# A change to a kernel

A Trainium2 kernel in raw Bass. Each change is traced through the code before it is run; then its result is given, and at the end why.

## The inputs

The reference program's inputs, by name, type and shape:

~~~text
L0_attn_x: float32 [1, 1024, 256]
L0_attn_Wq: float32 [256, 256]
L0_attn_Wk: float32 [64, 256]
L0_attn_Wv: float32 [64, 256]
L0_attn_Wo: float32 [256, 256]
L0_ffn_w_gate: float32 [256, 8]
L0_ffn_w1: float32 [8, 256, 512]
L0_ffn_w3: float32 [8, 256, 512]
L0_ffn_w2: float32 [8, 512, 256]
L1_attn_in_proj_w: float32 [10272, 256]
L1_attn_conv_w: float32 [6144, 1, 4]
L1_attn_conv_b: float32 [6144]
L1_attn_dt_bias: float32 [32]
L1_attn_A_log: float32 [32]
L1_attn_D: float32 [32]
L1_attn_norm_w: float32 [4096]
L1_attn_out_proj_w: float32 [256, 4096]
L1_ffn_w_gate: float32 [256, 1024]
L1_ffn_w_up: float32 [256, 1024]
L1_ffn_w_down: float32 [1024, 256]
~~~

## The kernel

This version passes the check below. Parts that the changes do not touch are left out, as marked.

~~~python
from contextlib import ExitStack
import concourse.bass as bass
from concourse import mybir
F32 = mybir.dt.float32
F32R = mybir.dt.float32r
BF16 = mybir.dt.bfloat16
U32 = mybir.dt.uint32
I32 = mybir.dt.int32
ALU = mybir.AluOpType
ACT = mybir.ActivationFunctionType
AX_X = mybir.AxisListType.X
P = 128
D = 256
S = 1024
TT = S // P
KD = D // P
BANK = 512
LN_EPS = 1e-5
class Space:
    def __init__(self, nc, ctx, prefix):
        self.nc, self.ctx, self.prefix, self.sems = nc, ctx, prefix, []
    def sb(self, name, shape, dt=F32):
        return self.ctx.enter_context(self.nc.sbuf_tensor(f"{self.prefix}_{name}", shape, dt))
    def ps(self, name, shape, dt=F32):
        return self.ctx.enter_context(self.nc.psum_tensor(f"{self.prefix}_{name}", shape, dt))
    def sem(self, name):
        self.sems.append(self.ctx.enter_context(self.nc.semaphore(f"{self.prefix}_{name}")))
        return self.sems[-1]
# ... lines 29 to 47 left out
        last = nc.vector.bn_stats(stats[:, t, :], x[:, t, :])
    return last
class LayerNorm:
    def __init__(self, sp, stats, banks, keep_f32=True, parts=None):
        self.banks = banks
        self.stats = stats
# ... lines 54 to 56 left out
        self.eps = sp.sb("ln_eps", [P, 1])
# ... lines 58 to 68 left out
    PAIRS = TT // 2
# ... lines 70 to 76 left out
        for half in range(2):
# ... lines 78 to 92 left out
        for half in range(2):
# ... lines 94 to 118 left out
EXPERTS = 8
# ... lines 120 to 128 left out
def moe_layer(nc, xres, stats, ident, route, w_gate, w1, w3, w2, rows, sums, pool_dma, tag):
    with ExitStack() as ctx:
        sp = Space(nc, ctx, tag)
# ... lines 132 to 134 left out
        eps = sp.sb("eps", [P, 1])
# ... lines 136 to 151 left out
        more = sp.sb("more_than", [P, EXPERTS, EXPERTS])
        count = sp.sb("items_of", [P, EXPERTS])
        upto = sp.sb("items_up_to", [P, EXPERTS])
        before = sp.sb("items_before", [P, EXPERTS])
# ... lines 156 to 179 left out
        out_ps = [sp.ps(f"out{b}", [P, BANK]) for b in range(2)]
# ... lines 181 to 234 left out
        def _(dve):
            step = 0
            def then(ins):
                nonlocal step
                step += 1
                ins.then_inc(q["router"], 1)
                dve.wait_ge(q["router"], step)
# ... lines 242 to 329 left out
            def weigh(i):
                b = i % 2
                dve.wait_ge(q["out_done"], i + 1)
                if i == 0:
                    dve.wait_ge(q["slot_w_done"], 1)
                if i >= 2:
                    dve.wait_ge(summed, 16 * (i - 1))
                nc.vector.tensor_scalar(y[b][:], out_ps[b][:, 0:D], slot_w[:, i:i + 1], None, ALU.mult).then_inc(q["y_done"], 1)
# ... lines 338 to 498 left out
def attention_layer(nc, xres, stats, ident, cos_t, sin_t, w_qkv, w_o, tag):
    with ExitStack() as ctx:
        sp = Space(nc, ctx, tag)
# ... lines 502 to 529 left out
        turn_ps = sp.ps("turn", [P, 4, P])
# ... lines 531 to 534 left out
        wh, wl = sp.sem("w_hi_done"), sp.sem("w_lo_done")
# ... lines 536 to 546 left out
        fin = sp.sem("added")
# ... lines 548 to 953 left out
def sparse_ffn_layer(nc, xres, stats, ident, w_gate, w_up, w_down, tag, is_last=False):
    with ExitStack() as ctx:
        sp = Space(nc, ctx, tag)
# ... lines 957 to 959 left out
        eps = sp.sb("eps", [P, 1])
# ... lines 961 to 984 left out
        out_ps = sp.ps("out", [P, D])
        w_parts = (("gate", 0), ("up", 0), ("gate", 1), ("up", 1), ("down", 0))
        loaded = {(n, c): sp.sem(f"{n}{c}_loaded") for n, c in w_parts}
        w_hi_done = sp.sem("w_hi_done")
        w_lo_done = {n: sp.sem(f"w_{n}_lo_done") for n in w_names}
        eps_done, mv_done, std_done, rstd_done = (sp.sem(n) for n in ("eps_done", "mv_done", "std_done", "rstd_done"))
        xn_done, x_turned, x_hi_done, x_lo_done = (sp.sem(n) for n in ("xn_done", "x_turned", "x_hi_done", "x_lo_done"))
        gate_done, up_done, silu_done, h_done = (sp.sem(n) for n in ("gate_done", "up_done", "silu_done", "h_done"))
        mag_done, sparse, steps = sp.sem("mag_done"), sp.sem("sparse"), sp.sem("sparsify_steps")
        h_turned, hT_hi_done, hT_lo_done = (sp.sem(n) for n in ("h_turned", "hT_hi_done", "hT_lo_done"))
        out_done, added = sp.sem("out_done"), sp.sem("added")
# ... lines 996 to 1024 left out
        def _(dve):
# ... lines 1026 to 1071 left out
            def add(t):
# ... lines 1073 to 1106 left out
            else:
# ... lines 1108 to 1110 left out
                dve.wait_ge(added, TT)
                token_stats(nc, stats, xres, (TT - 1,))
        @block.scalar
        def _(act):
            def split(n, c):
                act.wait_ge(loaded[n, c], 16)
                nc.scalar.copy(w_hi[n][:, :, part(n, c)], w_raw[n][:, :, part(n, c)]).then_inc(w_hi_done, 1)
            act.wait_ge(mv_done, TT)
            act.wait_ge(eps_done, 1)
            nc.scalar.activation(std[:], mv[:, :, 1], ACT.Sqrt, bias=eps[:]).then_inc(std_done, 1)
            split("gate", 0)
            split("up", 0)
            def x_high(t, b):
                act.wait_ge(x_turned, t + 1)
                nc.scalar.copy(xT_hi[b][:], xT_ps[:]).then_inc(x_hi_done, 1)
            def turned_high(t):
                for c in range(2):
# ... lines 1128 to 1130 left out
                    nc.scalar.copy(hT_hi[:, 4 * c:4 * c + 4, :], hT_ps[c][:]).then_inc(hT_hi_done, 1)
# ... lines 1132 to 1134 left out
            def body(t, b):
                first, last = static(t) and t == 0, static(t) and t == TT - 1
                for c in range(2):
                    act.wait_ge(gate_done, 2 * t + c + 1)
# ... lines 1139 to 1154 left out
        def _(pe):
            def turn_x(t, b):
# ... lines 1157 to 1161 left out
                last.then_inc(x_turned, 1)
            def ups(t, b, c, between=lambda: None):
# ... lines 1164 to 1167 left out
                for n, bank, done in (("gate", gate_ps[c], gate_done), ("up", up_ps[c], up_done)):
                    if static(t) and t == 0:
                        pe.wait_ge(w_lo_done[n], c + 1)
# ... lines 1171 to 1186 left out
            def down(t):
                pe.wait_ge(hT_lo_done, 2 * t + 2)
                if static(t) and t == 0:
                    pe.wait_ge(w_lo_done["down"], 1)
                else:
                    pe.wait_ge(added, t)
# ... lines 1193 to 1208 left out
HM = 32
PD = 128
NS_ = 128
G = 8
IN = HM * PD
# ... lines 1214 to 1216 left out
NORM_HEADS = IN // G // PD
NC = S // P
NORM_EPS = 1e-6
MASKED = -1e30
def conv_scalar(nc, out, ps, w, bias):
    return nc.scalar.activation(out, ps, ACT.Identity, bias=bias, scale=w(TAPS - 1))
# ... lines 1223 to 1225 left out
def mamba_layer(nc, xres, stats, ident, triangle, mask, in_w, conv_w, conv_b, dt_bias, a_log, d_skip, norm_w, out_w, tag):
    with ExitStack() as ctx:
        sp = Space(nc, ctx, tag)
        keep = dict(
            xhi=sp.sb("xnT_hi", [P, KD, S], F32R), xlo=sp.sb("xnT_lo", [P, KD, S], F32R),
            cT=sp.sb("cT", [P, G, S]),
            b_tok=sp.sb("b_tok", [P, G, NC - 1, NS_]),
# ... lines 1233 to 1248 stand in the diff
        dt, ncum, w_conv, b_conv = keep["dt"], keep["ncum"], keep["w_conv"], keep["b_conv"]
        wdt = sp.sb("w_dt", [P, KD, HM])
        wdt_hi = sp.sb("w_dt_hi", [P, KD, HM], F32R)
        wdt_lo = sp.sb("w_dt_lo", [P, KD, HM], F32R)
        bias = sp.sb("dt_bias", [P, HM])
        alog = sp.sb("a_log", [P, HM])
        a = sp.sb("a", [P, HM])
        tri = sp.sb("triangle", [P, P])
        ones = sp.sb("ones", [P, P])
        z = sp.sb("z", [P, NC, HM])
# ... lines 1259 to 1265 stand in the diff
        pre = [sp.sb(f"conv{n}", [P, S]) for n in range(2)]
        bT = [sp.sb(f"bT{b}", [P, S]) for b in range(2)]
        proj_ps = [sp.ps(f"proj{n}", [P, S]) for n in range(2)]
        turn_ps = [sp.ps(f"turn{n}", [P, 4, P]) for n in range(2)]
        cb_ps = [sp.ps(f"cb{n}", [P, 4, P]) for n in range(2)]
        ln = LayerNorm(sp, stats, [turn_ps_flat(t) for t in turn_ps + cb_ps], keep_f32=False, parts=(keep["xhi"], keep["xlo"]))
        small_in, wdt_in, wdt_split = sp.sem("small_in"), sp.sem("w_dt_in"), sp.sem("w_dt_split")
        w_in = [sp.sem(f"w_in{b}") for b in range(2)]
        w_hi_done, w_lo_done = sp.sem("w_hi_done"), sp.sem("w_lo_done")
# ... lines 1275 to 1280 stand in the diff
        ctx.callback(sp.clear_sems)
        block = ctx.enter_context(nc.Block())
        def edge(g):
            return (isinstance(g, int) and g == 0), (isinstance(g, int) and g == G - 1)
        def is_group(g, k):
# ... lines 1286 to 1294 left out
        def _(sync):
            sync.dma_start(wdt[:], in_w[:, DT0:DT0 + HM].rearrange("(k p) n -> p k n", p=P)).then_inc(wdt_in, 16)
# ... lines 1297 to 1299 left out
            for dst, src in small:
                sync.dma_start(dst, src).then_inc(small_in, 16)
# ... lines 1302 to 1304 left out
                    sync.dma_start(w_raw[b][:, :, n, :], src).then_inc(w_in[b], 16)
            load(0, 0)
            load(1, 1)
            load_head(sync, in_w, keep["w_raw"], 0, head_in)
            with sync.Fori(0, G // 2 - 1) as i:
# ... lines 1310 to 1319 stand in the diff
                pool.wait_ge(w_hi_done, g + 1)
                nc.gpsimd.tensor_tensor(w_lo[b][:], w_raw[b][:], f32(w_hi[b][:]), ALU.subtract).then_inc(w_lo_done, 1)
            with pool.Fori(0, G // 2) as i:
                for b in range(2):
                    low(2 * i + b, b)
            pool.wait_ge(head_split, 1)
            nc.gpsimd.tensor_tensor(keep["w_lo"][0][:], keep["w_raw"][:], f32(keep["w_hi"][0][:]),
                                    ALU.subtract).then_inc(head_split, 1)
        @block.vector
        def _(dve):
# ... lines 1330 to 1332 left out
            def then(ins):
                nonlocal n
                n += 1
                ins.then_inc(step, 1)
                dve.wait_ge(step, n)
            def step_sizes():
# ... lines 1339 to 1344 left out
                then(nc.vector.scalar_tensor_tensor(dt[:], z[:], 0.0, z2[:], ALU.max, ALU.add))
                then(nc.vector.scalar_tensor_tensor(adt[:], dt[:], -1.0, a[:].unsqueeze(1).broadcast_to(heads), ALU.mult, ALU.mult))
            def decays():
                dve.wait_ge(cum_mm, 1)
# ... lines 1349 to 1360 stand in the diff
                tile = HM + G * n + g
                for k in (2, 1, 0):
                    dve.wait_ge(first_tap, 2 * g + n + 1) if k == 2 else dve.wait_ge(tapped, 6 * g + 3 * n + 2 - k)
                    conv_tap(nc, pre[n][:], proj_ps[n][:], w(tile), k).then_inc(tapped, 1)
            def body(g, b):
                taps(g, 0)
                if is_group(g, 1):
                    decays()
                taps(g, 1)
# ... lines 1370 to 1376 stand in the diff
            nc.scalar.copy(wdt_hi[:], wdt[:]).then_inc(wdt_split, 1)
            def high(g, b):
                act.wait_ge(w_in[b], 32 * (g // 2 + 1) if isinstance(g, int) else 16 * (g - b) + 32)
                if not isinstance(g, int) or g >= 2:
                    act.wait_ge(projected, 2 * (g - 1))
                nc.scalar.copy(w_hi[b][:], w_raw[b][:]).then_inc(w_hi_done, 1)
            ln.scalar(nc, before_copies=lambda: high(0, 0))
            act.wait_ge(small_in, 7 * 16)
            def step_sizes():
                act.wait_ge(step, 2)
                nc.scalar.activation(z2[:], z2[:], ACT.Exp).then_inc(act_step, 1)
                act.wait_ge(consts, 1)
                act.wait_ge(act_step, 1)
                nc.scalar.activation(a[:], alog[:], ACT.Exp)
                nc.scalar.activation(z2[:], z2[:], ACT.Ln, bias=ones[:, 0:1]).then_inc(act_step, 1)
            def decays():
                act.wait_ge(step, 6)
                nc.scalar.activation(keep["to_end"][:], z2[:], ACT.Exp)
# ... lines 1395 to 1402 stand in the diff
                if not edge(g)[0]:
                    act.wait_ge(silu_done, 2 * g - 1 + n)
                conv_scalar(nc, pre[n][:].unsqueeze(1), proj_ps[n][:].unsqueeze(1), lambda k: w_conv[:, bass.ds(tile, 1), k],
                            b_conv[:, bass.ds(tile, 1)]).then_inc(first_tap, 1)
            def silu(g, b, n):
                act.wait_ge(tapped, 6 * g + 3 * n + 3)
# ... lines 1409 to 1414 left out
                nc.scalar.activation(out, pre[n][:].unsqueeze(1), ACT.Silu).then_inc(silu_done, 1)
            def copy_b(g):
                for half in range(2):
                    act.wait_ge(b_turned, 2 * g + half + 1)
                    c = 4 - half
                    nc.scalar.copy(b_tok[:, bass.ds(g, 1), 4 * half:4 * half + c, :],
                                   turn_ps[half][:, 0:c, :].unsqueeze(1)).then_inc(b_copied, 1)
            def copy_cb(g):
                for half in range(2):
                    act.wait_ge(cb_mm, 2 * g + half + 1)
                    nc.scalar.copy(cb[:, bass.ds(g, 1), 4 * half:4 * half + 4, :], cb_ps[half][:].unsqueeze(1)).then_inc(cb_copied, 1)
# ... lines 1426 to 1445 left out
            nc.scalar.copy(keep["w_hi"][0][:], keep["w_raw"][:]).then_inc(head_split, 1)
# ... lines 1447 to 1449 left out
        def _(pe):
            ln.tensor(nc, ident)
            def project(g, b, n):
                pe.wait_ge(w_lo_done, g + 1)
                pe.wait_ge(tapped, 6 * g - 3 + 3 * n) if not edge(g)[0] else None
# ... lines 1455 to 1462 left out
            def turn_b(g, b):
                pe.wait_ge(silu_done, 2 * g + 1)
                if is_group(g, 1):
                    pe.wait_ge(cumT_done, 2)
# ... lines 1467 to 1491 left out
            def running_sums():
                pe.wait_ge(consts, 1)
                pe.wait_ge(step, 4)
                flat = cb_ps[1][:].rearrange("p c n -> p (c n)")
                rhs = adt[:].rearrange("p c h -> p (c h)")
# ... lines 1497 to 1507 stand in the diff
                project(g, b, 0)
                if is_group(g, 1):
                    running_sums()
                if not first:
# ... lines 1512 to 1520 left out
            turn_b(G - 1, 1)
            products(G - 1, 1)
def load_head(sync, in_w, w_raw, n, loaded):
    for m, col in enumerate((X0, 0)):
        src = in_w[:, bass.ds(col + n * PD, PD)].rearrange("(k p) n -> p k n", p=P)
# ... lines 1526 to 1544 stand in the diff
        states = sp.sb("states", [P, NC - 1, PD])
        v = sp.sb("v", [P, NORM_HEADS + 2, S])
# ... lines 1547 to 1574 stand in the diff
        PAIRS = TT // 2
        OUT_PAIRS = ((0, None), (1, 2), (3, None), (None, None))
        SUMS = NORM_HEADS - 1
        def is_at(n, k):
            return isinstance(n, int) and n == k
        def after(n, k):
            return not isinstance(n, int) or n >= k
        def v_row(j):
            jn = j % NORM_HEADS
            return jn + 2 if jn >= 2 else 2 * (j // NORM_HEADS) + jn
        def heads(eng, body):
            for n in range(G):
                body(n, n, n // NORM_HEADS)
            with eng.Fori(1, HM // G - 1) as i:
                for j in range(G):
                    body(i * G + j, j, i * (G // NORM_HEADS) + j // NORM_HEADS)
            for n in range(HM - G, HM):
# ... lines 1592 to 1598 stand in the diff
                load_head(sync, in_w, w_raw, n, w_in[b])
            def load_out(gw):
                if after(gw, 1):
                    sync.wait_ge(q["out_mm"], PAIRS * gw)
                src = out_w[bass.ds(gw * NORM_HEADS * PD, NORM_HEADS * PD), :].rearrange("(j p) d -> p j d", p=P)
                sync.dma_start(w_out[:], src).then_inc(w_out_in, 16)
# ... lines 1605 to 1635 stand in the diff
            def xend_of(n):
                if after(n, 1):
                    pool.wait_ge(q["state_mm"], n)
                for half in range(2):
                    cs = slice(4 * half, min(4 * half + 4, NC - 1))
                    pool.wait_ge(q["xdt_done"], 2 * n + half + 1)
                    nc.gpsimd.tensor_tensor(xend[:, cs, :], xdt[:, cs, :], to_end[:, cs, bass.ds(n, 1)]
                                            .broadcast_to([P, cs.stop - cs.start, PD]), ALU.mult).then_inc(q["xend_done"], 1)
            def sum_squares(n, j, gw):
                jn = j % NORM_HEADS
                if jn:
                    pool.wait_ge(q["squared"], n + 1)
                    pool.wait_ge(q["summed"], SUMS * gw + jn - 1)
                    nc.gpsimd.tensor_tensor(squares[:], squares[:], gs[j % 2][:], ALU.add).then_inc(q["summed"], 1)
            def scale_out(gw):
                pool.wait_ge(w_out_in, 16 * (gw + 1))
                nc.gpsimd.tensor_tensor(w_out[:], w_out[:], norm_w[:, bass.ds(gw * NORM_HEADS, NORM_HEADS)]
                                        .unsqueeze(2).broadcast_to([P, NORM_HEADS, D]), ALU.mult).then_inc(q["w_out_scaled"], 1)
# ... lines 1654 to 1670 stand in the diff
        def _(dve):
            def w(n):
                return lambda k: w_conv[:, bass.ds(n, 1), k]
            def tap(n, j, k):
                if k == 2:
                    dve.wait_ge(q["first_tap"], n + 1)
                else:
                    dve.wait_ge(q["tapped"], 3 * n + 2 - k)
                conv_tap(nc, xs[j % 2][:], proj_ps[:], w(n), k).then_inc(q["tapped"], 1)
            def scale_x(n):
                for half in range(2):
                    dve.wait_ge(q["x_turned"], 2 * n + half + 1)
                    if after(n, 1):
                        dve.wait_ge(q["state_mm"], n)
                        dve.wait_ge(q["xend_done"], 2 * n)
                    nc.vector.tensor_tensor(xdt[:, 4 * half:4 * half + 4, :], turn_ps[half][:],
                                            dt[:, 4 * half:4 * half + 4, bass.ds(n, 1)].broadcast_to([P, 4, PD]),
                                            ALU.mult).then_inc(q["xdt_done"], 1)
            def weigh(n, g, half):
                cs = slice(4 * half, 4 * half + 4)
                dve.wait_ge(q["decay_done"], 2 * n + half + 1)
                nc.vector.tensor_tensor(decay[:, cs, :], decay[:, cs, :], cb[:, g, cs, :], ALU.mult).then_inc(q["weighed"], 1)
            def scan_state(n, c):
                new = turn_ps[c // 4][:, c % 4, :]
                if c == 0:
                    dve.wait_ge(q["state_mm"], n + 1)
                    if after(n, 1):
                        dve.wait_ge(q["y_mm"], n)
                    nc.vector.tensor_copy(states[:, 0, :], new).then_inc(q["state_done"], 1)
                else:
                    dve.wait_ge(q["state_done"], (NC - 1) * n + c)
# ... lines 1702 to 1712 stand in the diff
                    dve.wait_ge(q["out_mm"], PAIRS * gw)
                nc.vector.tensor_tensor(v[:, v_row(j), :], xs[b][:], gs[b][:], ALU.mult).then_inc(q["v_done"], 1)
            def copy_sums(gw):
                dve.wait_ge(q["norm_mm"], gw + 1)
                if after(gw, 1):
                    dve.wait_ge(q["std_done"], gw)
                nc.vector.tensor_copy(sums[:], turn_ps[1][:, 3, 0:TT]).then_inc(q["sums_done"], 1)
            def norm(gw):
# ... lines 1721 to 1729 stand in the diff
                    last = nc.vector.scalar_tensor_tensor(xres[:, t, :], out[:, m, :], rnorm[:, t:t + 1],
                                                          xres[:, t, :], ALU.mult, ALU.add)
                last.then_inc(q["added"], 1)
            def body(n, j, gw):
# ... lines 1734 to 1756 stand in the diff
            for k in (2, 1, 0):
                tap(0, 0, k)
            scale_x(0)
            for half in range(2):
                weigh(0, 0, half)
# ... lines 1762 to 1764 left out
            for p in range(PAIRS):
                add_out(G - 1, p, tail_ps[p])
                dve.wait_ge(q["added"], PAIRS * (G - 1) + p + 1)
                token_stats(nc, stats, xres, (2 * p, 2 * p + 1))
        @block.scalar
        def _(act):
            def high(n, b):
                act.wait_ge(w_in[b], 32 * ((n + 1) // 2) if isinstance(n, int) else 16 * (n + b))
                if after(n, 2):
                    act.wait_ge(q["gate_projected"], n - 1)
                nc.scalar.copy(w_hi[b][:], w_raw[:]).then_inc(q["w_hi_done"], 1)
            def tap(n, j):
                act.wait_ge(q["x_projected"], n + 1)
                if after(n, 2):
                    act.wait_ge(q["v_done"], n - 1)
                conv_scalar(nc, xs[j % 2][:].unsqueeze(1), proj_ps[:].unsqueeze(1), lambda k: w_conv[:, bass.ds(n, 1), k],
                            b_conv[:, bass.ds(n, 1)]).then_inc(q["first_tap"], 1)
            def x_of(n, j):
                act.wait_ge(q["tapped"], 3 * n + 3)
                nc.scalar.activation(xs[j % 2][:], xs[j % 2][:], ACT.Silu).then_inc(q["x_done"], 1)
            def gate_of(n, j, gw):
                act.wait_ge(q["gate_projected"], n + 1)
                jn2 = (j - 2) % NORM_HEADS
                if after(n, 2):
                    if jn2 == 0:
                        act.wait_ge(q["v_done"], n - 1)
# ... lines 1791 to 1809 stand in the diff
                act.wait_ge(q["v_done"], n + 1)
                if jn == 0 and after(n, 1):
                    act.wait_ge(q["norm_mm"], gw)
                nc.scalar.activation((gs[j % 2] if jn else squares)[:], v[:, v_row(j), :], ACT.Square).then_inc(q["squared"], 1)
            def norm(gw):
                act.wait_ge(q["sums_done"], gw + 1)
                if after(gw, 1):
                    act.wait_ge(q["rnorm_done"], gw)
# ... lines 1818 to 1838 stand in the diff
        @block.tensor
        def _(pe):
            def project(n, j, m):
                b = j % 2
                if m == 0:
                    if after(n, 1):
                        pe.wait_ge(q["w_lo_done"], n)
                    if after(n, 1):
                        pe.wait_ge(q["gate_done"], n)
                else:
                    pe.wait_ge(q["tapped"], 3 * n + 3)
                for half in range(2):
                    cols = slice(half * BANK, (half + 1) * BANK)
                    for k in range(KD):
# ... lines 1853 to 1869 stand in the diff
                    pe.wait_ge(q["sums_done"], gw)
                if after(n, 1):
                    pe.wait_ge(q["state_done"], (NC - 1) * n)
                for half in range(2):
# ... lines 1874 to 1876 left out
                    last.then_inc(q["x_turned"], 1)
            def in_chunks(n):
                if after(n, 1):
                    pe.wait_ge(q["y_done"], n)
                for c in range(NC):
                    if c % 4 == 0:
                        pe.wait_ge(q["weighed"], 2 * n + c // 4 + 1)
                        pe.wait_ge(q["xdt_done"], 2 * n + c // 4 + 1)
                    last = nc.tensor.matmul(y_ps[:, c * P:(c + 1) * P], xdt[:, c, :], decay[:, c, :],
                                            start=(c % 4 == 0), stop=False, skip_group_check=True)
                last.then_inc(q["in_chunk"], 1)
            def new_states(n, g, sums_of):
                for c in range(NC - 1):
                    if c % 4 == 0:
                        pe.wait_ge(q["xend_done"], 2 * n + c // 4 + 1)
# ... lines 1892 to 1895 left out
                last.then_inc(q["state_mm"], 1)
            def from_states(n):
                pe.wait_ge(q["state_done"], (NC - 1) * (n + 1))
                pe.wait_ge(q["cgrow_done"], n + 1)
                for c in range(1, NC):
                    last = nc.tensor.matmul(y_ps[:, c * P:(c + 1) * P], states[:, c - 1, :], cgrow[:, (c - 1) * P:c * P],
                                            start=False, stop=True, skip_group_check=True)
                last.then_inc(q["y_mm"], 1)
            def norm_sums(gw):
                pe.wait_ge(q["summed"], SUMS * (gw + 1))
                for t in range(TT):
# ... lines 1907 to 1920 stand in the diff
                                            w_out[:, jn, :], start=(jn == 0), stop=(jn == NORM_HEADS - 1))
                if m == 1:
                    last.then_inc(q["out_mm"], 1)
            def body(n, j, gw):
                b = (j // NORM_HEADS + 1) % 2
                pairs = OUT_PAIRS[j % NORM_HEADS] if after(gw, 1) else (None, None)
# ... lines 1927 to 1954 stand in the diff
            for p in range(PAIRS):
                for m in range(2):
                    project_out(G - 1, (G - 1) % 2, p, m, tail_ps[p])
                if p == 0:
                    norm_sums(G - 1)
def routing_tables(nc, keep, xres, ident, stats, x, ident_in, triangle, places):
# ... lines 1961 to 1964 left out
    with ExitStack() as ctx:
        sp = Space(nc, ctx, "main")
# ... lines 1967 to 1977 left out
        def _(sync):
            sync.dma_start(xres[:], x.rearrange("b (t p) d -> p (b t) d", p=P)).then_inc(loaded, 16)
            sync.dma_start(ident[:], ident_in).then_inc(loaded, 16)
            sync.dma_start(eights[:], places.partition_broadcast(P)).then_inc(loaded, 16)
            sync.dma_start(upper_f[:], triangle).then_inc(upper_in, 16)
            sync.wait_ge(cleared, 1)
            for n in range(2):
                for scratch in route["dram"][n]:
                    sync.dma_start(scratch[S:ROWS, :], zeros[:]).then_inc(spare_rows, 16)
# ... lines 1987 to 1989 left out
        def _(pool):
            nc.gpsimd.memset(zeros[:], 0.0).then_inc(cleared, 1)
            nc.gpsimd.iota(counted[:], [[1, P]], base=0, channel_multiplier=0).then_inc(made, 1)
            nc.gpsimd.iota(tokens[:], [[0, CHOICES], [P, TT]], base=1, channel_multiplier=1).then_inc(made, 1)
            nc.gpsimd.iota(spares[:], [[0, 1]], base=S + 1, channel_multiplier=1).then_inc(made, 1)
# ... lines 1995 to 2008 left out
def macaron_kernel(nc, x, out, ident_in, triangle, mask, places, cos_t, sin_t, moe_gate, moe_w1, moe_w3, moe_w2,
                   w_qkv, w_o, ffn_gate, ffn_up, ffn_down, in_w, conv_w, conv_b, dt_bias, a_log, d_skip, norm_w, out_w):
    with ExitStack() as ctx:
        sp = Space(nc, ctx, "main")
        xres = sp.sb("residual", [P, TT, D])
        ident = sp.sb("ident", [P, P])
        stats = sp.sb("token_stats", [P, TT, 6])
# ... lines 2016 to 2028 left out
        with nc.Block() as block:
            @block.sync
            def _(sync):
                sync.dma_start(out.rearrange("b (t p) d -> p (b t) d", p=P), xres[:]).then_inc(stored, 16)
# ... lines 2033 to 2039 left out
    half = np.arange(ROT, dtype=np.float32)
# ... lines 2041 to 2071 left out
~~~

## The check

Each version is built for the chip and then run in the instruction-level simulator with its race detector on. The run must end, and the outputs must be finite and agree with the reference within bounds. A version can fail by a data race, a semaphore race, a deadlock, NaN or inf, wrong values, a read of memory that it has not written, or a refusal by the build. The simulator fills memory that was never written with NaN and refuses most reads of bytes that still belong to an earlier tile.

## Change 1, to the kernel above

~~~diff
--- before.py
+++ after.py
@@ -1233,16 +1233,17 @@
             cb=sp.sb("cb", [P, G, NC, P]),
             dt=sp.sb("dt", [P, NC, HM]), ncum=sp.sb("neg_cum", [P, NC, HM]),
             to_end=sp.sb("decay_to_end", [P, NC, HM]), chunk_decay=sp.sb("chunk_decay", [P, NC, HM]),
-            cumT=sp.sb("cumT", [P, S], F32R),
+            cum_all=sp.sb("cum_all", [P, S]),
             w_conv=sp.sb("w_conv", [P, CONV_TILES, TAPS]), b_conv=sp.sb("b_conv", [P, CONV_TILES]),
             d_skip=sp.sb("d_skip", [P, HM]), norm_w=sp.sb("norm_w", [P, HM]),
             w_raw=sp.sb("w_in", [P, KD, 2, P]),
             w_hi=[sp.sb(f"w_in_hi{b}", [P, KD, 2, P], F32R) for b in range(2)],
             w_lo=[sp.sb(f"w_in_lo{b}", [P, KD, 2, P], F32R) for b in range(2)],
         )
-        prepare(nc, xres, stats, ident, triangle, in_w, conv_w, conv_b, dt_bias, a_log, d_skip, norm_w, keep, tag + "_prep")
-        scan_heads(nc, xres, stats, ident, mask, in_w, out_w, keep, tag + "_scan")
-def prepare(nc, xres, stats, ident, triangle, in_w, conv_w, conv_b, dt_bias, a_log, d_skip, norm_w, keep, tag):
+        cums = nc.dram_tensor(f"{tag}_cums", (HM, S), F32).ap()
+        prepare(nc, xres, stats, ident, triangle, in_w, conv_w, conv_b, dt_bias, a_log, d_skip, norm_w, cums, keep, tag + "_prep")
+        scan_heads(nc, xres, stats, ident, in_w, out_w, cums, keep, tag + "_scan")
+def prepare(nc, xres, stats, ident, triangle, in_w, conv_w, conv_b, dt_bias, a_log, d_skip, norm_w, cums, keep, tag):
     with ExitStack() as ctx:
         sp = Space(nc, ctx, tag)
         cT, b_tok, cb = keep["cT"], keep["b_tok"], keep["cb"]
@@ -1259,7 +1260,8 @@
         z2 = sp.sb("z2", [P, NC, HM])
         adt = sp.sb("a_dt", [P, NC, HM])
         total = sp.sb("total", [P, NC, HM])
-        cstack = sp.sb("cum_stack", [P, NC, P])
+        cum_tok = sp.sb("cum_tok", [P, NC, HM])
+        cum_rows = sp.sb("cum_rows", [HM, S])
         w_raw = [sp.sb(f"w_bc{b}", [P, KD, 2, P]) for b in range(2)]
         w_hi = [sp.sb(f"w_bc_hi{b}", [P, KD, 2, P], F32R) for b in range(2)]
         w_lo = [sp.sb(f"w_bc_lo{b}", [P, KD, 2, P], F32R) for b in range(2)]
@@ -1275,6 +1277,7 @@
         dt_mm, cum_mm, cum_turned = sp.sem("dt_mm"), sp.sem("cum_mm"), sp.sem("cum_turned")
         step, act_step, cumT_done = sp.sem("vector_step"), sp.sem("scalar_step"), sp.sem("cumT_done")
         consts = sp.sem("consts")
+        cums_stored, cum_in = sp.sem("cums_stored"), sp.sem("cum_in")
         head_in, head_split = sp.sem("head_in"), sp.sem("head_split")
         projected, first_tap, tapped, silu_done = (sp.sem(n) for n in ("projected", "first_tap", "tapped", "silu_done"))
         b_turned, b_copied, cb_mm, cb_copied = (sp.sem(n) for n in ("b_turned", "b_copied", "cb_mm", "cb_copied"))
@@ -1310,10 +1313,14 @@
                 for b in range(2):
                     sync.wait_ge(w_lo_done, 2 * i + b + 1)
                     load(2 * i + b + 2, b)
+            sync.wait_ge(cumT_done, 2)
+            sync.dma_start(cums, cum_rows[:]).then_inc(cums_stored, 16)
+            sync.wait_ge(cums_stored, 16)
+            sync.dma_start(keep["cum_all"][:], cums[0, :].partition_broadcast(P)).then_inc(cum_in, 16)
+            sync.wait_ge(cum_in, 16)
         @block.gpsimd
         def _(pool):
             nc.gpsimd.memset(ones[:], 1.0).then_inc(consts, 1)
-            nc.gpsimd.memset(cstack[:], 0.0).then_inc(consts, 1)
             pool.wait_ge(wdt_split, 1)
             nc.gpsimd.tensor_tensor(wdt_lo[:], wdt[:], f32(wdt_hi[:]), ALU.subtract).then_inc(wdt_split, 1)
             def low(g, b):
@@ -1349,12 +1356,10 @@
                 flat = cb_ps[1][:].rearrange("p c n -> p (c n)")
                 cum = flat[:, 0:NC * HM].rearrange("p (c h) -> p c h", h=HM)
                 tot = flat[:, NC * HM:2 * NC * HM].rearrange("p (c h) -> p c h", h=HM)
-                dve.wait_ge(consts, 2)
                 then(nc.vector.tensor_scalar(ncum[:], cum, -1.0, None, ALU.mult))
                 nc.vector.tensor_copy(total[:], tot)
-                nc.vector.tensor_copy(cstack[:, :, 0:HM].bitcast(F32R), cum)
+                nc.vector.tensor_copy(cum_tok[:], cum)
                 then(nc.vector.tensor_tensor(z2[:], tot, ncum[:], ALU.add))
-                then(nc.vector.tensor_tensor(cstack[:, :, HM:2 * HM], cum, cstack[:, :, 0:HM], ALU.subtract))
             def w(tile):
                 return lambda k: w_conv[:, bass.ds(tile, 1), k]
             def taps(g, n):
@@ -1370,7 +1375,7 @@
                 if is_group(g, 0):
                     step_sizes()
             groups(dve, body)
-            dve.wait_ge(step, 7)
+            dve.wait_ge(step, 6)
         @block.scalar
         def _(act):
             act.wait_ge(wdt_in, 16)
@@ -1395,8 +1400,8 @@
                 nc.scalar.activation(keep["chunk_decay"][:], total[:], ACT.Exp)
                 for half in range(2):
                     act.wait_ge(cum_turned, half + 1)
-                    nc.scalar.copy(keep["cumT"][:, half * BANK:(half + 1) * BANK],
-                                   turn_ps[half][:].rearrange("p c n -> p (c n)")).then_inc(cumT_done, 1)
+                    nc.scalar.copy(cum_rows[:, half * BANK:(half + 1) * BANK],
+                                   turn_ps[half][0:HM].rearrange("p c n -> p (c n)")).then_inc(cumT_done, 1)
             def tap(g, n):
                 tile = HM + G * n + g
                 act.wait_ge(projected, 2 * g + n + 1)
@@ -1497,11 +1502,11 @@
                 nc.tensor.matmul(flat[:, 0:NC * HM], tri[:], rhs, start=True, stop=True)
                 nc.tensor.matmul(flat[:, NC * HM:2 * NC * HM], ones[:], rhs, start=True, stop=True).then_inc(cum_mm, 1)
             def turn_sums():
-                pe.wait_ge(step, 7)
+                pe.wait_ge(step, 6)
                 pe.wait_ge(b_copied, 2)
                 for half in range(2):
                     for c in range(4):
-                        last = nc.tensor.transpose(turn_ps[half][:, c, :], cstack[:, 4 * half + c, :], ident)
+                        last = nc.tensor.transpose(turn_ps[half][0:HM, c, :], cum_tok[:, 4 * half + c, :], ident)
                     last.then_inc(cum_turned, 1)
             def body(g, b):
                 first = edge(g)[0]
@@ -1526,19 +1531,19 @@
         sync.dma_start(w_raw[:, :, m, :], src).then_inc(loaded, 16)
 def turn_ps_flat(t):
     return t[:].rearrange("p c n -> p (c n)")
-def scan_heads(nc, xres, stats, ident, mask, in_w, out_w, keep, tag):
+def scan_heads(nc, xres, stats, ident, in_w, out_w, cums, keep, tag):
     with ExitStack() as ctx:
         sp = Space(nc, ctx, tag)
         xhi, xlo, cT, b_tok, cb = (keep[n] for n in ("xhi", "xlo", "cT", "b_tok", "cb"))
         dt, ncum, to_end, chunk_decay = (keep[n] for n in ("dt", "ncum", "to_end", "chunk_decay"))
-        cumT, w_conv, b_conv, d_skip, norm_w = (keep[n] for n in ("cumT", "w_conv", "b_conv", "d_skip", "norm_w"))
+        cum_all = keep["cum_all"]
+        w_conv, b_conv, d_skip, norm_w = (keep[n] for n in ("w_conv", "b_conv", "d_skip", "norm_w"))
         w_raw, w_hi, w_lo = keep["w_raw"], keep["w_hi"], keep["w_lo"]
         w_out = sp.sb("w_out", [P, NORM_HEADS, D])
         xs = [sp.sb(f"x{b}", [P, S]) for b in range(2)]
         gs = [sp.sb(f"gate{b}", [P, S]) for b in range(2)]
         xdt = sp.sb("x_dt", [P, NC, PD])
         xend = sp.sb("x_to_end", [P, NC - 1, PD])
-        sel = sp.sb("select", [P, P], F32R)
         grow = sp.sb("exp_cum", [P, S])
         cgrow = sp.sb("c_exp_cum", [P, S - P])
         decay = sp.sb("decay", [P, NC, P])
@@ -1547,28 +1552,25 @@
         squares = sp.sb("squares", [P, S])
         ones = sp.sb("ones", [P, 2])
         eps = sp.sb("eps", [P, 1])
+        landed = sp.sb("landed", [P, 1])
         sums = sp.sb("sums", [P, TT])
         std = sp.sb("std", [P, TT])
         rnorm = sp.sb("rnorm", [P, TT])
-        bmask = sp.sb("mask", [P, P], BF16)
-        bident = sp.sb("ident_bf16", [P, P], BF16)
-        mask_f32 = decay[:, 0, :]
         proj_ps = sp.ps("proj", [P, S])
         turn_ps = [sp.ps(f"turn{n}", [P, 4, P]) for n in range(2)]
         y_ps = sp.ps("y", [P, S])
-        cum_ps = sp.ps("cum", [P, 4, P])
-        out_ps = sp.ps("out", [P, 2, D])
-        tail_ps = [out_ps] + [proj_ps[:, n * BANK:(n + 1) * BANK].rearrange("p (m d) -> p m d", m=2) for n in range(2)]
-        tail_ps.append(cum_ps[:].rearrange("p (m c) n -> p m (c n)", m=2))
-        names = ("w_hi_done", "w_lo_done", "w_out_scaled", "consts", "selected", "x_projected", "first_tap", "tapped",
-                 "x_done", "gate_projected", "gate_done", "x_turned", "xdt_done", "xend_done", "cum_spread",
-                 "grow_done", "cum_masked", "decay_done", "cgrow_done", "weighed", "in_chunk", "state_mm",
+        out_ps = [sp.ps(f"out{b}", [P, 2, D]) for b in range(2)]
+        spare = [proj_ps[:, n * BANK:(n + 1) * BANK].rearrange("p (m d) -> p m d", m=2) for n in range(2)]
+        tail_ps = [out_ps[0], out_ps[1], *spare]
+        names = ("w_hi_done", "w_lo_done", "w_out_scaled", "consts", "x_projected", "first_tap", "tapped",
+                 "x_done", "gate_projected", "gate_done", "x_turned", "xdt_done", "xend_done",
+                 "grow_done", "decay_done", "cgrow_done", "weighed", "masked", "in_chunk", "state_mm",
                  "state_done", "y_mm", "y_done", "v_done", "squared", "summed", "norm_mm", "sums_done", "std_done",
                  "rnorm_done", "out_mm", "added")
         q = {n: sp.sem(n) for n in names}
         w_in = [sp.sem(f"w_in{b}") for b in range(2)]
         w_out_in = sp.sem("w_out_in")
-        mask_in = sp.sem("mask_in")
+        cum_in, grow_in = sp.sem("cum_in"), sp.sem("grow_in")
         ctx.callback(sp.clear_sems)
         block = ctx.enter_context(nc.Block())
         LAST = HM - 1
@@ -1592,7 +1594,15 @@
                 body(n, n % G, n // NORM_HEADS)
         @block.sync
         def _(sync):
-            sync.dma_start(mask_f32, mask).then_inc(mask_in, 16)
+            def spread(n, dst, landed):
+                sync.dma_start(dst[:].unsqueeze(1), cums[bass.ds(n, 1), :].partition_broadcast(P)).then_inc(landed, 16)
+            def load_cum(n):
+                sync.wait_ge(q["decay_done"], 2 * n)
+                spread(n, cum_all, cum_in)
+            def load_grow(n):
+                if after(n, 1):
+                    sync.wait_ge(q["cgrow_done"], n)
+                spread(n, grow, grow_in)
             def load(n, b):
                 if after(n, 2):
                     sync.wait_ge(q["w_lo_done"], n - 1)
@@ -1605,31 +1615,34 @@
             for n in range(G):
                 if n:
                     load(n, n % 2)
-                if n == NORM_HEADS + 1:
+                    load_cum(n)
+                load_grow(n)
+                if n == NORM_HEADS - 1:
                     load_out(0)
             with sync.Fori(1, HM // G) as i:
                 for j in range(G):
                     load(i * G + j, j % 2)
-                    if j % NORM_HEADS == 1:
+                    load_cum(i * G + j)
+                    load_grow(i * G + j)
+                    if j % NORM_HEADS == 0:
                         load_out(2 * i - 1 + j // NORM_HEADS)
             load_out(G - 1)
         @block.gpsimd
         def _(pool):
             nc.gpsimd.memset(ones[:], 1.0).then_inc(q["consts"], 1)
             nc.gpsimd.memset(eps[:], NORM_EPS).then_inc(q["consts"], 1)
-            nc.gpsimd.tensor_copy(bident[:], ident).then_inc(q["consts"], 1)
-            pool.wait_ge(mask_in, 16)
-            nc.gpsimd.tensor_copy(bmask[:], mask_f32).then_inc(q["consts"], 1)
+            masked_fill = nc.gpsimd.to_reg(MASKED)
             def low(n, b):
                 pool.wait_ge(q["w_hi_done"], n)
                 nc.gpsimd.tensor_tensor(w_lo[b][:], w_raw[:], f32(w_hi[b][:]), ALU.subtract).then_inc(q["w_lo_done"], 1)
-            def select(n):
+            def mask_later(n):
                 if after(n, 1):
-                    pool.wait_ge(q["cum_spread"], 2 * n)
-                nc.gpsimd.tensor_tensor(sel[:], ident[:, bass.ds(n, 1)].broadcast_to([P, P]),
-                                        ident[:, bass.ds(n + HM, 1)].broadcast_to([P, P]), ALU.add).then_inc(q["selected"], 1)
+                    pool.wait_ge(cum_in, 16 * n)
+                nc.gpsimd.tensor_tensor(landed[:], eps[:], eps[:], ALU.add)
+                nc.gpsimd.affine_select(cum_all[:], cum_all[:], [[0, NC], [1, P]], ALU.is_ge, masked_fill, base=0,
+                                        channel_multiplier=-1).then_inc(q["masked"], 1)
             def cgrow_of(n, g):
-                pool.wait_ge(q["grow_done"], 2 * n + 2)
+                pool.wait_ge(q["grow_done"], n + 1)
                 if after(n, 1):
                     pool.wait_ge(q["y_mm"], n)
                 nc.gpsimd.tensor_tensor(cgrow[:], cT[:, g, P:], grow[:, P:], ALU.mult).then_inc(q["cgrow_done"], 1)
@@ -1654,17 +1667,19 @@
             def body(n, j, gw):
                 if not (is_at(n, LAST) or is_at(n, LAST - 1)):
                     low(n + 2, j % 2)
-                    select(n + 2)
                 if j % NORM_HEADS == NORM_HEADS - 1:
                     scale_out(gw)
                 if not is_at(n, LAST):
                     cgrow_of(n + 1, (j + 1) % G)
+                    if not is_at(n, LAST - 1):
+                        mask_later(n + 2)
                     xend_of(n + 1)
                 sum_squares(n, j, gw)
             low(1, 1)
-            select(0)
+            pool.wait_ge(q["consts"], 2)
+            mask_later(0)
             cgrow_of(0, 0)
-            select(1)
+            mask_later(1)
             xend_of(0)
             heads(pool, body)
         @block.vector
@@ -1702,11 +1717,13 @@
                     nc.vector.scalar_tensor_tensor(states[:, c, :], states[:, c - 1, :],
                                                    chunk_decay[:, c, bass.ds(n, 1)], new,
                                                    ALU.mult, ALU.add).then_inc(q["state_done"], 1)
-            def finish(n, j, gw):
-                b, jn = j % 2, j % NORM_HEADS
+            def skip(n, j):
+                b = j % 2
                 dve.wait_ge(q["y_mm"], n + 1)
                 nc.vector.scalar_tensor_tensor(xs[b][:], xs[b][:], d_skip[:, bass.ds(n, 1)], y_ps[:],
                                                ALU.mult, ALU.add).then_inc(q["y_done"], 1)
+            def gated(n, j, gw):
+                b, jn = j % 2, j % NORM_HEADS
                 dve.wait_ge(q["y_done"], n + 1)
                 dve.wait_ge(q["gate_done"], n + 1)
                 if jn == 2 and after(gw, 1):
@@ -1721,9 +1738,10 @@
                 dve.wait_ge(q["std_done"], gw + 1)
                 nc.vector.reciprocal(rnorm[:], std[:]).then_inc(q["rnorm_done"], 1)
                 dve.wait_ge(q["rnorm_done"], gw + 1)
-            def add_out(gw, p, out=out_ps):
+            def add_out(gw, p, out=None):
                 if p is None:
                     return
+                out = out_ps[p % 2] if out is None else out
                 dve.wait_ge(q["out_mm"], PAIRS * gw + p + 1)
                 for m in range(2):
                     t = 2 * p + m
@@ -1734,23 +1752,21 @@
                 pairs = OUT_PAIRS[j % NORM_HEADS] if after(gw, 1) else (None, None)
                 more = not is_at(n, LAST)
                 if more:
-                    tap(n + 1, j + 1, 2)
-                    tap(n + 1, j + 1, 1)
+                    for k in (2, 1, 0):
+                        tap(n + 1, j + 1, k)
                 for c in range(NC - 1):
                     scan_state(n, c)
-                    if more and c == 1:
-                        tap(n + 1, j + 1, 0)
-                    if more and c == 3:
-                        weigh(n + 1, (j + 1) % G, 0)
                 if pairs[0] == 0:
                     copy_sums(gw - 1)
                 if pairs[1] is not None:
                     add_out(gw - 1, pairs[0])
                 if more:
-                    weigh(n + 1, (j + 1) % G, 1)
-                finish(n, j, gw)
-                if not is_at(n, LAST):
+                    for half in range(2):
+                        weigh(n + 1, (j + 1) % G, half)
+                skip(n, j)
+                if more:
                     scale_x(n + 1)
+                gated(n, j, gw)
                 if pairs[0] == 0:
                     norm(gw - 1)
                 add_out(gw - 1, pairs[0] if pairs[1] is None else pairs[1])
@@ -1791,19 +1807,16 @@
                     else:
                         act.wait_ge(q["summed"], SUMS * (gw - (j % NORM_HEADS < 2)) + jn2)
                 nc.scalar.activation(gs[j % 2][:], proj_ps[:], ACT.Silu).then_inc(q["gate_done"], 1)
-            def grow_of(n, half):
-                act.wait_ge(q["cum_spread"], 2 * n + half + 1)
-                if after(n, 1):
-                    act.wait_ge(q["cgrow_done"], n)
-                nc.scalar.activation(grow[:, half * BANK:(half + 1) * BANK], cum_ps[:].rearrange("p c n -> p (c n)"),
-                                     ACT.Exp).then_inc(q["grow_done"], 1)
+            def grow_of(n):
+                act.wait_ge(grow_in, 16 * (n + 1))
+                nc.scalar.activation(grow[:], grow[:], ACT.Exp).then_inc(q["grow_done"], 1)
             def decay_of(n, half):
-                act.wait_ge(q["cum_masked"], 2 * n + half + 1)
+                act.wait_ge(q["masked"], n + 1)
                 if after(n, 1):
                     act.wait_ge(q["in_chunk"], n)
-                for c in range(4):
-                    m = 4 * half + c
-                    last = nc.scalar.activation(decay[:, m, :], cum_ps[:, c, :], ACT.Exp, bias=ncum[:, m, bass.ds(n, 1)])
+                for m in range(4 * half, 4 * half + 4):
+                    last = nc.scalar.activation(decay[:, m, :], cum_all[:, m * P:(m + 1) * P], ACT.Exp,
+                                                bias=ncum[:, m, bass.ds(n, 1)])
                 last.then_inc(q["decay_done"], 1)
             def square(n, j, gw):
                 jn = j % NORM_HEADS
@@ -1818,21 +1831,21 @@
                 nc.scalar.activation(std[:], sums[:], ACT.Sqrt, bias=eps[:], scale=1.0 / (NORM_HEADS * PD)).then_inc(q["std_done"], 1)
             def ahead(n, j, gw, norm_of=None):
                 tap(n, j)
+                grow_of(n)
                 for half in range(2):
-                    grow_of(n, half)
                     decay_of(n, half)
-                if norm_of is not None:
-                    norm(norm_of)
                 if after(n, 1) and not is_at(n, LAST):
                     high(n + 1, 1 - j % 2)
                 x_of(n, j)
                 gate_of(n, j, gw)
+                if norm_of is not None:
+                    norm(norm_of)
             def body(n, j, gw):
                 if not is_at(n, LAST):
                     ahead(n + 1, j + 1, gw + (j % NORM_HEADS == NORM_HEADS - 1), gw - 1 if j % NORM_HEADS == 0 and after(n, 1) else None)
                 square(n, j, gw)
             high(1, 1)
-            act.wait_ge(q["consts"], 4)
+            act.wait_ge(q["consts"], 2)
             ahead(0, 0, 0)
             heads(act, body)
             norm(G - 1)
@@ -1853,17 +1866,6 @@
                         last = matmul3(nc, proj_ps[:, cols], (w_hi[b][:, k, m, :], w_lo[b][:, k, m, :]),
                                        (xhi[:, k, cols], xlo[:, k, cols]), start=(k == 0), stop=(k == KD - 1))
                 last.then_inc(q[("x_projected", "gate_projected")[m]], 1)
-            def spread(n, half):
-                if half == 0:
-                    pe.wait_ge(q["selected"], n + 1)
-                if half or after(n, 1):
-                    pe.wait_ge(q["decay_done"], 2 * n + half)
-                nc.tensor.matmul(cum_ps[:].rearrange("p c n -> p (c n)"), sel[:], cumT[:, half * BANK:(half + 1) * BANK],
-                                 start=True, stop=True).then_inc(q["cum_spread"], 1)
-            def mask_out(n, half):
-                pe.wait_ge(q["grow_done"], 2 * n + half + 1)
-                nc.tensor.matmul(cum_ps[:], bident[:], bmask[:].unsqueeze(1).broadcast_to([P, 4, P]),
-                                 start=False, stop=True, skip_group_check=True).then_inc(q["cum_masked"], 1)
             def turn(n, j, gw):
                 pe.wait_ge(q["x_done"], n + 1)
                 if after(gw, 1) and (j - 1) % NORM_HEADS == 0:
@@ -1907,14 +1909,17 @@
                     last = nc.tensor.matmul(turn_ps[1][:, 3, t:t + 1], squares[:, t * P:(t + 1) * P], ones[:, 0:1],
                                             start=True, stop=True)
                 last.then_inc(q["norm_mm"], 1)
-            def project_out(gw, b, p, m, out=out_ps):
+            def project_out(gw, b, p, m, out=None):
                 if p is None:
                     return
                 if p == 0 and m == 0:
                     pe.wait_ge(q["w_out_scaled"], gw + 1)
                     pe.wait_ge(q["v_done"], NORM_HEADS * (gw + 1))
-                if m == 0 and out is out_ps and (p or after(gw, 1)):
-                    pe.wait_ge(q["added"], PAIRS * gw + p)
+                if m == 0 and out is None and (p >= 2 or after(gw, 1)):
+                    pe.wait_ge(q["added"], PAIRS * gw + p - 1)
+                if m == 0 and out is not None and p == 0:
+                    pe.wait_ge(q["added"], PAIRS * gw)
+                out = out_ps[p % 2] if out is None else out
                 cols = slice((2 * p + m) * P, (2 * p + m + 1) * P)
                 for jn in range(NORM_HEADS):
                     last = nc.tensor.matmul(out[:, m, :], v[:, v_row(b * NORM_HEADS + jn), cols],
@@ -1927,28 +1932,19 @@
                 more = not is_at(n, LAST)
                 if more:
                     project(n + 1, j + 1, 0)
-                    spread(n + 1, 0)
                 in_chunks(n)
                 new_states(n, j, gw - 1 if pairs[0] == 0 else None)
+                for m in range(2):
+                    project_out(gw - 1, b, pairs[0], m)
                 if more:
-                    mask_out(n + 1, 0)
-                project_out(gw - 1, b, pairs[0], 0)
-                if more:
-                    spread(n + 1, 1)
-                project_out(gw - 1, b, pairs[0], 1)
-                if more:
-                    mask_out(n + 1, 1)
                     project(n + 1, j + 1, 1)
                 from_states(n)
                 if more:
                     turn(n + 1, j + 1, gw)
                 for m in range(2):
                     project_out(gw - 1, b, pairs[1], m)
-            pe.wait_ge(q["consts"], 4)
+            pe.wait_ge(q["consts"], 2)
             project(0, 0, 0)
-            for half in range(2):
-                spread(0, half)
-                mask_out(0, half)
             project(0, 0, 1)
             turn(0, 0, 0)
             heads(pe, body)
~~~

### Trace

1. The diff, hunk by hunk.
 - `keep`: `cumT` (F32R) becomes `cum_all` [128,1024] F32; new DRAM `cums` (32,1024); signatures change.
 - `prepare` buffers: `cstack` goes, `cum_tok` and `cum_rows` come; new semaphores `cums_stored`, `cum_in`.
 - `prepare` sync: store to `cums`, then broadcast row 0. Pool: the `cstack` memset goes.
 - `prepare` vector, scalar, tensor: `step` ends at 6; transposes write `turn_ps[half][0:HM]`.
 - `scan_heads` buffers: `sel`, `bmask`, `bident`, `cum_ps` go; `landed` and a second `out_ps` come; semaphore names change.
 - `scan_heads` sync: `load_cum`, `load_grow`, `load_out` moved. Pool: `select` becomes `mask_later`.
 - Vector: taps grouped, `finish` split into `skip` and `gated`. Scalar: `grow_of` whole row, `norm` later. Tensor: `spread` and `mask_out` go; `project_out` alternates banks.

2. Space. PSUM in the scan is proj 2, turn 2, y 2, out 2: 8 banks, which fit. SBUF in the scan loses `sel` (512 B) and two 256 B tiles and gains only `landed`. In `prepare`, 4096 B becomes 1024 + 4096 B, growth of 1 KiB. The large printed scan buffers (`v` 24 KiB, `xs`, `gs`, `squares` and others) are absent there, so it is not the near-limit block. Closed.

3. `prepare` step count. Does PE read `cum_tok` before it is written? `then(ncum)` is step 5, `total` and `cum_tok` copies follow without increments, then `then(z2)` is step 6. The Trainium skill states a strict FIFO queue (PSUM page) in which the next operation does not start until the pipe empties (VectorE page), but the VectorE page warns that the drain is not a visibility fence; a semaphore or one intervening DVE operation removes the stale read. Here the `z2` operation intervenes and its completion carries the increment. `pe.wait_ge(step, 6)` follows it. Closed. The removed `consts` 2 wait guarded only the removed memset; `ones` still has count 1 waited by PE and ACT.

4. Transpose shapes. Input [128,32], output [32,128] on partitions 0–31, F32 on both sides with `ident`. `cum_rows[:, half*512...]` is [32,512], matching `turn_ps[half][0:HM]` flattened. Both halves increment `cumT_done`, so `sync.wait_ge(cumT_done, 2)` covers all of `cum_rows`.

5. DRAM. The store completes at `cums_stored` 16 before the broadcast reads row 0; `cum_in` 16 is awaited before the block ends. The DMA page's rule that only the completion semaphore orders dependent DMAs is obeyed. Row h of `cums` is head h, since `cum_tok` has h innermost. Head 0's `cum_all` is ready for `mask_later(0)`.

6. `cum_all` in the scan. `load_cum(1)` waits `decay_done` 2, so both halves of head 0 were read. `mask_later(1)` waits `cum_in` 16, and `decay_of(1)` waits `masked` 2. Middle n=12: load at `decay_done` 24, mask at 192, decay at `masked` 13. Last n=31: 62, 496, 32. At most one DMA is in flight on `cum_in`, because the next load depends on a decay behind the previous mask. Closed.

7. `grow`. `load_grow(n)` waits `cgrow_done` n, `grow_of(n)` waits 16(n+1), and `cgrow_of(n)` waits `grow_done` n+1. n=0: none, 16, 1. n=31: 31, 512, 32. The in-place Exp sits between landing and the Pool read. Destination [128,1,1024] agrees with the broadcast of a one-row slice.

8. Mask meaning. The pattern `[[0, NC], [1, P]]` with multiplier −1 gives l − p ≥ 0, so later rows l ≥ source s are kept; others become −1e30 and Exp yields 0. Kept terms are cum[l] − cum[s], formed by `bias=ncum`. The operand is SBUF on Pool, which is legal. It is written flat [128,1024] for 8×128 elements; the Trainium skill does not say how the builder compares these shapes.

9. `landed`. Is `eps` written first? `pool.wait_ge(q["consts"], 2)` precedes `mask_later(0)`. Rewrites of `landed` are chained: `mask_later(1)` waits `cum_in`, behind `decay_done`, behind `masked` 1, behind the first rewrite. Nobody reads it.

10. Deadlock around Pool. In Pool body(n), `mask_later(n+2)` stands before `xend_of(n+1)` and needs decay n+1, hence `in_chunk` n+1. PE's `in_chunks(n)` needs `y_done` n, `weighed` and `xdt_done` of n, all from earlier bodies. Decay n+1 also needs `masked` n+2, issued in Pool body(n−1), and sits behind `grow_of(n+1)`, which needs `cgrow_of(n)`, also Pool body(n−1). That one needs `y_mm` n from PE body(n−1). No edge returns to Pool body(n) after its mask.
 First trip: decay 0 → load 1 → mask 1 → `xend_of(0)`. PE body(0) then supplies `in_chunk` 1 for decay 1.

11. Weights. `low(n+2)` needs `high(n+2)`, which follows decay n+1 and needs `load(n+2)`. Sync reaches it after `load_cum(n+1)` (decay n) and `load_grow(n+1)` (`cgrow_done` n+1). Both are earlier work. Closed.

12. `load_out`. `NORM_HEADS` is 4. `load_out(0)` follows head 3's loads, needing `cgrow_done` 3 from Pool body(1); `scale_out(0)` is in Pool body(3). `load_out(1)` follows head 8's loads, needing decay 7 and `cgrow_of(7)` from Pool body(6), before `scale_out(1)` in body(7). Its `out_mm` 4 comes from pair 3 in PE body(6). The loop with i=1..3 issues 1..6, and 7 follows. With load at head 9 this would have needed Pool body(7) itself, so the shift is required and present.

13. Output banks. Pair index 4gw+p reuses the bank of the pair two earlier, needing `added` 4gw+p−1, exactly the wait. gw=0: p=2 waits 1, p=3 waits 2. gw=1: p=0 waits 3, p=1 waits 4. Tail: p=0 waits 28, freeing both banks; `v_done` 32 implies the last `gate_done`, freeing `proj_ps`. The two m groups in one bank run one after another, so the second's clear meets no open sum. DVE reads only after `out_mm`.

14. Vector order. Taps of n+1 need ACT `tap(n+1)` and `project(n+1,0)`, not this head's scan. `scale_x(n+1)` before `gated(n)` waits `x_turned`, `state_mm` n+1 and `xend_done` 2n+2; `turn(n+1)` needs `x_done` and `state_done`, not `v_done` n+1. `skip` writes `xs[b]` and `gated` waits `y_done` n+1. ACT `square(n)` waits `v_done` n+1 after `ahead(n+1)`, which does not wait on it.

15. Moved `norm`. At n=4, ACT `norm(0)` follows `gate_of(5)`. That needs `gate_projected` 6 and `summed` 3, from PE body(4) and Pool body(3). DVE `norm(0)` comes after `gated(4)`, whose `gate_done` 5 predates this. `turn(5)` waits `sums_done` 1, from `copy_sums(0)` earlier in DVE body(4). No cycle.

16. Forecast. No fault emerged. The riskiest new access is the Pool's in-place mask on `cum_all` between a DMA and the decay reads; `pool.wait_ge(cum_in, 16 * n)` with `sync.wait_ge(q["decay_done"], 2 * n)` closes it. The residual risk is the builder's acceptance of the select's shape and lines left out. A pass is expected.

Verdict before the run: it passes the check (chance of passing: 79 in 100).

### Result

The version passed the check. It also gave the right result on a Trainium2 chip.

## Why change 1 passed

A near version deadlocked:

~~~text
DeadlockException: Deadlock detected!
simulate(): machine quiescent with 42 timeline(s) still parked — deadlock:
  core 0 I-12193: parked on SemWait { wait: SyncWait { sync_type: semaphore, id: 182, ant_name: Some("ssm_scan_cgrow_done"), wait_mode: sem_ge_imm, wait_value: Some(5), wait_reg: None }, receive_overhead_ns: 0 }
  core 0 I-12496: parked on SemWait { wait: SyncWait { sync_type: semaphore, id: 163, ant_name: Some("ssm_scan_w_out_in"), wait_mode: sem_ge_imm, wait_value: Some(16), wait_reg: None }, receive_overhead_ns: 35 }
[cut]
~~~

From that version to this one:

~~~diff
--- before.py
+++ after.py
@@ -1618,5 +1618,5 @@
                     load_cum(n)
                 load_grow(n)
-                if n == NORM_HEADS + 1:
+                if n == NORM_HEADS - 1:
                     load_out(0)
             with sync.Fori(1, HM // G) as i:
@@ -1625,5 +1625,5 @@
                     load_cum(i * G + j)
                     load_grow(i * G + j)
-                    if j % NORM_HEADS == 1:
+                    if j % NORM_HEADS == 0:
                         load_out(2 * i - 1 + j // NORM_HEADS)
             load_out(G - 1)
~~~

The tightest place is the in-order sync queue, which carries the `grow` reloads and the `w_out` load that Pool waits for. `load_grow(n)` waits for `cgrow_done` n, and `cgrow_of(n)` gives count n+1 from Pool body(n−1). Pool body(3) runs `scale_out(0)`, which waits for `w_out_in` 16, before `cgrow_of(4)`, which gives count 5.

In the near version `load_out(0)` stood behind `load_grow(5)`. That wait needs count 5, so sync and Pool waited on each other. The message shows both waits: `cgrow_done` 5 and `w_out_in` 16. The engine names are read from the code; the message prints only ids.

Here `if n == NORM_HEADS - 1:` puts the load behind `load_grow(3)`, which needs count 3 from Pool body(1). In the loop `if j % NORM_HEADS == 0:` puts `load_out(1)` behind head 8, which needs count 8 from Pool body(6), before `scale_out(1)` in body(7). At head 9 it would need count 9, issued in body(7) after that scale; this second cycle is not run, since the first stops the kernel earlier. The rule, that a queue stuck at a wait issues nothing behind it, is read from the code and shown by the message. The chip's pass is a separate result.

The trace in hindsight. Step 12 decided it: it traced `load_out(0)` to Pool body(1) and `load_out(1)` to body(6), and named the cycle that a load at head 9 would make. It did not work out the same cycle at head 5, which the near run met first. Steps 10 and 11 closed the cycles through the mask and the weights. Step 8 left the builder's acceptance of the select's shape open; the result settles it. Step 2 judged the SBUF space without a total, and the build settles that too. Step 16 ranked the in-place mask as the riskiest access; the near run shows the position of `load_out` was at least as delicate.

To carry over. When new waiting loads join an in-order DMA queue, check for each load already there that the waits now ahead of it need nothing its own consumer issues later. Work out the first such load and one loop trip with real counts.
